# A change to a kernel

A Trainium2 kernel in raw Bass. Each change is traced through the code before it is run; then its result is given, and at the end why.

## The inputs

From the reference program:

~~~python
kernel_name = 'mk_gnn_preln_d4_gnn_r8_1b7988'
~~~

The reference program's inputs, by name, type and shape:

~~~text
x: float32 [6250, 128]
src: int32 [106250]
dst: int32 [106250]
edge_attr_128: float32 [106250, 128]
L0_gnn_W: float32 [128, 128]
L0_gnn_a: float32 [256]
L1_gnn_W1_w: float32 [128, 128]
L1_gnn_W1_b: float32 [128]
L1_gnn_W2_w: float32 [128, 128]
L1_gnn_W2_b: float32 [128]
L1_gnn_Watt_w: float32 [128, 128]
L1_gnn_Watt_b: float32 [128]
L1_gnn_a: float32 [256, 1]
L2_gnn_W_pre: float32 [128, 128]
L2_gnn_b_pre: float32 [128]
L2_gnn_W_conv: float32 [3, 128, 128]
L2_gnn_b_conv: float32 [3, 128]
L2_gnn_W_upd: float32 [3, 256, 128]
L2_gnn_b_upd: float32 [3, 128]
L3_gnn_W_f: float32 [384, 128]
L3_gnn_b_f: float32 [128]
L3_gnn_W_s: float32 [384, 128]
L3_gnn_b_s: float32 [128]
~~~

## The kernel

This version passes the check below. Parts that the changes do not touch are left out, as marked.

~~~python
from contextlib import ExitStack
import concourse.bass as bass
from concourse import mybir
F32 = mybir.dt.float32
BF16 = mybir.dt.bfloat16
I32 = mybir.dt.int32
ALU = mybir.AluOpType
ACT = mybir.ActivationFunctionType
AX = mybir.AxisListType
RMAX = bass.bass_isa.ReduceOp.max
P = 128
N = 6250
E = 106250
D = 128
BLKS = -(-N // P)
TAIL = N - (BLKS - 1) * P
NB = BLKS + 3
# ... lines 18 to 21 left out
PADKEY = BLKS * P
U = 4
RING = 4
ARING = 10
TILES = 880
BATCHES = TILES // U
PITCH = TILES + 1
ROWS = -(-E // P)
CHUNKS = -(-TILES // P)
# ... lines 31 to 37 stand in the diff
SR = 4
# ... lines 39 to 44 stand in the diff
    def peeled(s):
        if load is None:
            step(s, s % ring)
        else:
            step(s, s % ring, load.words(s, 1)[0] if load.lag <= s < count + load.lag else None)
    head = head or -(-max(lag, 1) // ring)
    for s in range(head * ring):
        peeled(s)
    if count > head * ring:
        with eng.Fori(head, count // ring) as i:
            words = load.words(i * ring, ring) if load else None
            for r in range(ring):
                step(i * ring + r, r, *([words[r]] if load else []))
    for s in range(count, count + lag):
        peeled(s)
class BlockWords:
    def __init__(self, nc, eng, table, lag):
        self.nc, self.eng, self.table, self.lag = nc, eng, table, lag
    def words(self, s, n):
        return self.nc.values_load_multi_w_load_instructions(
            self.table[0:1, bass.ds(s - self.lag, n)], engines=[self.eng.engine], min_val=0, max_val=0x3F3F3F3F,
            skip_runtime_bounds_check_because="a word holds four numbers below 64")[1]
    def blocks(self, word):
        return [self.nc.s_assert_within(
            self.eng.snap((word >> (8 * k)) & 63), 0, BLKS - 1,
            skip_runtime_bounds_check_because="a tile's block is counted over BLKS - 1 blocks") for k in range(U)]
def past(s, lag):
    return not isinstance(s, int) or s >= lag
def within(s, count):
    return not isinstance(s, int) or s < count
def hold_wait(eng, passed):
    eng.sem_inc(passed, 1)
def gnn(nc, io, out):
    with ExitStack() as ctx:
        def sb(name, shape, dt=F32):
            return ctx.enter_context(nc.sbuf_tensor(name, shape, dt))
# ... lines 81 to 83 left out
        def sem(name):
            in_use.append(nc.alloc_semaphore(name=name))
            return in_use[-1]
        def release():
            nc.clear_and_free_semaphores(list(in_use))
            in_use.clear()
            nc.all_engine_barrier()
        slab_x = sb("slab_x", [P, SLAB])
        slab_h = sb("slab_h", [P, SLAB])
# ... lines 93 to 107 stand in the diff
        ones = sb("ones", [P, P])
        stats = sb("stats", [P, 4, NB])
        by_src = {"idx": sb("src_idx", [P, TILES], I32), "lo": sb("src_lo", [P, TILES]),
                  "words": sb("src_words", [1, BATCHES], I32), "same": sb("src_same", [P, TILES])}
# ... lines 112 to 117 stand in the diff
        sorted_dst = dram("sorted_dst", [P, PITCH * REC])
        pairs = dram("pairs", [ROWS + 1, 2 * P], I32)
        tab0 = dram("tab0", [NB * P, W_ATT])
        tab1 = dram("tab1", [NB * P, W_ATT])
        tab2 = [dram(f"tab2_{n}", [NB * P, D]) for n in range(3)]
        tab3 = dram("tab3", [NB * P, 2 * D])
        weights, biases = {}, {}
        for name, width in (("l0", W_ATT), ("l1", W_ATT), ("l1w2", D), ("pre", D), ("td", 2 * D), ("ts", 2 * D),
                            ("edge", 2 * D)) + tuple((f"{k}{n}", D) for n in range(3) for k in ("agg", "own")):
# ... lines 127 to 130 left out
        def constants():
            made = sem("c_made")
            with nc.Block() as block:
                @block.gpsimd
                def _(pool):
                    pool.memset(ident[:], 0.0).then_inc(made, 1)
# ... lines 137 to 141 left out
                    pool.iota(part[:], pattern=[[0, 1]], base=0, channel_multiplier=1,
                              allow_small_or_imprecise_dtypes=True)
                    pool.wait_ge(made, 4)
                    pool.affine_select(out=ident[:], in_=ident[:], compare_op=ALU.not_equal, fill=1.0, base=0,
                                       pattern=[[-1, P]], channel_multiplier=1).then_inc(made, 1)
                    pool.affine_select(out=tri[:], in_=tri[:], compare_op=ALU.is_gt, fill=0.0, base=0,
                                       pattern=[[1, P]], channel_multiplier=-1).then_inc(made, 1)
                @block.vector
# ... lines 150 to 158 stand in the diff
            return {"record": home[:, 0:COLS * REC].rearrange("p (c w) -> p c w", w=REC),
                    "slot": home[:, COLS * REC:COLS * (REC + 1)].bitcast(I32),
                    "key": col(0).bitcast(I32), "nbr": col(1).bitcast(I32), "blk": col(2), "mask": col(3),
                    "scan": col(4), "pos": col(5), "int": col(6).bitcast(I32), "int2": col(7).bitcast(I32),
                    "mask2": col(6), "scan2": col(7)}
        cnt = sb("cnt", [P, 64])
        base = sb("base", [P, 64])
        start = sb("start", [P, 4])
        start_i = sb("start_i", [P, 2], I32)
        bucket = sb("bucket", [P, 8])
        part = sb("part", [P, 1])
# ... lines 170 to 173 left out
        def place_edges(tag, key_in, nbr_in, home, table, order, with_loops, scatter_of=None):
            v = sort_views(home)
            loaded, ready, chain = sem(f"{tag}_loaded"), sem(f"{tag}_ready"), sem(f"{tag}_chain")
            counted, placed, summed = sem(f"{tag}_counted"), sem(f"{tag}_placed"), sem(f"{tag}_summed")
            picked = sem(f"{tag}_picked")
            cleared, masked, passed = sem(f"{tag}_cleared"), sem(f"{tag}_masked"), sem(f"{tag}_passed")
            listed, numbered = sem(f"{tag}_listed"), sem(f"{tag}_numbered")
# ... lines 181 to 185 left out
            with ExitStack() as local, nc.Block() as block:
# ... lines 187 to 191 left out
                def _(sp):
# ... lines 193 to 221 left out
                    sp.dma_start(table[:, 0:TILES * REC], fill).then_inc(cleared, 16)
                    sp.wait_ge(cleared, 16)
                @block.vector
                def _(dve):
                    count = [0]
                    def link(ins):
                        count[0] += 1
                        ins.then_inc(chain, 1)
                        dve.wait_ge(chain, count[0])
# ... lines 231 to 249 left out
                        link(dve.tensor_tensor(v["mask"], v["key"], v["nbr"], ALU.is_equal))
                        link(dve.scalar_tensor_tensor(rec[:, :, 2], v["mask"], -1000.0, rec[:, :, 1],
                                                      ALU.mult, ALU.add))
# ... lines 253 to 263 left out
                    def count_step(s, r):
                        if past(s, 2):
                            dve.wait_ge(masked, s - 1)
                        dve.tensor_scalar(v[("mask", "pos")[r]], v["blk"], lane[:, bass.ds(s, 1)], 0.0,
                                          ALU.is_equal, ALU.add, accum_out=cnt[:, bass.ds(s, 1)]).then_inc(masked, 1)
# ... lines 269 to 294 left out
                    dve.tensor_tensor(start[0:BUCKETS, 0:1], number(4), number(1), ALU.mult).then_inc(counted, 1)
# ... lines 296 to 313 left out
                                      start[0:BUCKETS, 1:2], None, ALU.is_ge)
                    dve.tensor_scalar(v["mask"][0:BUCKETS, 0:TILES - COLS], tile_no[0:BUCKETS, COLS:TILES],
                                      start[0:BUCKETS, 1:2], None, ALU.is_ge).then_inc(counted, 1)
                    dve.wait_ge(summed, 5 if with_loops else 4)
                    link(dve.tensor_copy(base[:, 0:BUCKETS], bas[:, 0:BUCKETS]))
                    tb = rows2[:, 0:TILES]
                    dve.tensor_copy(tb[:, 0:512], til[:, 0, :])
                    link(dve.tensor_copy(tb[:, 512:TILES], til[:, 1, 0:TILES - 512]))
# ... lines 322 to 331 stand in the diff
                    for k in range(1, U):
                        link(dve.tensor_single_scalar(quad[:, :, k], quad[:, :, k], 8 * k, ALU.logical_shift_left))
                        link(dve.tensor_tensor(order["words"][:, :], order["words"][:, :], quad[:, :, k],
                                               ALU.bitwise_or))
                    def place_pair(i):
                        done = i * 6 + BUCKETS
                        pair = [(i * 2 + u, v[("mask", "mask2")[u]], v[("scan", "scan2")[u]]) for u in range(2)]
                        for u, (b, mask, scan) in enumerate(pair):
# ... lines 340 to 343 left out
                        for u, (b, mask, scan) in enumerate(pair):
                            dve.wait_ge(masked, done + 1 + u)
                            dve.tensor_tensor_scan(scan, mask, mask, base[:, bass.ds(b, 1)],
                                                   ALU.add, ALU.max).then_inc(masked, 1)
                        for u, (b, mask, scan) in enumerate(pair):
                            dve.wait_ge(masked, done + 3 + 2 * u)
                            hold_wait(dve, passed)
                            dve.copy_predicated(v["pos"], mask.bitcast(I32), scan).then_inc(masked, 1)
# ... lines 352 to 360 left out
                def _(pe):
# ... lines 362 to 381 left out
                    pe.wait_ge(counted, 5 if with_loops else 4)
# ... lines 383 to 393 left out
                def _(pool):
# ... lines 395 to 398 left out
                    if with_loops:
                        pool.wait_ge(chain, 3)
# ... lines 401 to 413 left out
        def scatter(pool, tag, home, table, first=0, count=COLS // SU):
            v = sort_views(home)
            staged, passed = sem(f"{tag}_staged"), sem(f"{tag}_passed")
# ... lines 417 to 419 left out
            def step(s, r):
                if within(s, count):
                    if past(s, SR):
                        pool.wait_ge(sent[r], ((s - r) // SR) * (16 * SU) if isinstance(s, int)
                                     else (s - r) * (16 * SU // SR))
                    pool.tensor_copy(scatter_rec[:, r, :],
                                     record[:, bass.ds(s * (SU * REC) + first * SU * REC, SU * REC)])
                    pool.tensor_copy(scatter_slot[:, r, :], v["slot"][:, bass.ds(s * SU + first * SU, SU)]
                                     ).then_inc(staged, 1)
                if past(s, 1):
                    before = (r - 1) % SR
                    pool.wait_ge(staged, s)
                    hold_wait(pool, passed)
                    for k in range(SU):
                        pool.indirect_dma_start(
                            out=target,
                            out_offset=bass.IndirectOffsetOnAxis(ap=scatter_slot[:, before, k:k + 1], axis=0),
                            in_=scatter_rec[:, before, k * REC:(k + 1) * REC], in_offset=None
                        ).then_inc(sent[before], 16)
# ... lines 439 to 448 left out
        def load_source_order():
# ... lines 450 to 457 left out
            with ExitStack() as local, nc.Block() as block:
                ends = [local.enter_context(nc.psum_tensor(f"ls_end{i}", [P, 1024], F32)) for i in range(2)]
# ... lines 460 to 521 left out
        def load_weights(pool_program=None):
# ... lines 523 to 530 left out
            with ExitStack() as local, nc.Block() as block:
                beside(block, pool_program)
                ps = [local.enter_context(nc.psum_tensor(f"w_ps{i}", [P, 512], F32)) for i in range(5)]
# ... lines 534 to 592 left out
                    def link(ins):
                        count[0] += 1
                        ins.then_inc(chain, 1)
                        dve.wait_ge(chain, count[0])
# ... lines 597 to 614 left out
        def dense(tag, sources, mats, bias, width, target=None, target2=None, table=None, relu=False,
# ... lines 616 to 626 left out
            with ExitStack() as local, nc.Block() as block:
# ... lines 628 to 631 left out
                def _(act):
                    def step(s, r):
                        if within(s, DBATCHES):
                            if past(s, 2):
                                act.wait_ge(turned, s - 1)
                            for i, src in enumerate(sources):
                                last = act.activation(stage[r][:, i, :, :], src[:, bass.ds(s * DB, DB), :], ACT.Copy)
                            last.then_inc(staged, 1)
                        if past(s, 1):
                            q = s - 1
                            act.wait_ge(turned, q + 1)
                            if past(s, 3):
                                act.wait_ge(produced, q - 1)
                            act.activation(tsb[1 - r], tp[1 - r][:, 0:ns * DB, :], ACT.Copy).then_inc(copied, 1)
                    steps(act, DBATCHES, 2, 1, step)
                @block.tensor
                def _(pe):
                    def step(s, r):
                        if within(s, DBATCHES):
                            pe.wait_ge(staged, s + 1)
                            if past(s, 2):
                                pe.wait_ge(copied, s - 1)
                            for i in range(ns):
                                for u in range(DB):
                                    last = pe.transpose(tp[r][:, i * DB + u, :], stage[r][:, i, u, :], ident[:])
                            last.then_inc(turned, 1)
                        if past(s, 1):
                            q = s - 1
                            pe.wait_ge(copied, q + 1)
                            if past(s, 3):
                                pe.wait_ge(evacuated, q - 1)
                            for u in range(DB):
                                for i in range(ns):
                                    last = pe.matmul(op[1 - r][:, u, 0:width], tsb[1 - r][:, i * DB + u, :],
                                                     mats[i][:, :], start=(i == 0), stop=(i == ns - 1))
                            last.then_inc(produced, 1)
                    steps(pe, DBATCHES, 2, 1, step)
                @block.vector
                def _(dve):
                    def step(q, r):
# ... lines 672 to 677 left out
                        for dst, at, w in halves:
                            if bias is None:
                                last = dve.tensor_copy(dst, op[r][:, :, at:at + w])
                            else:
                                last = dve.tensor_tensor(dst, op[r][:, :, at:at + w],
                                                         bias[:, at:at + w].unsqueeze(1).to_broadcast([P, DB, w]),
                                                         ALU.add)
                        if relu:
                            last.then_inc(added, 1)
                            dve.wait_ge(added, q + 1)
                            last = dve.tensor_scalar(halves[0][0], halves[0][0], 0.0, None, ALU.max)
                        if own_column is not None:
                            last = dve.tensor_tensor(own[:, bass.ds(q * DB, DB)], op[r][:, :, own_column],
                                                     bias[:, own_column:own_column + 1].to_broadcast([P, DB]),
                                                     ALU.add)
                        last.then_inc(evacuated, 1)
                    steps(dve, DBATCHES, 2, 0, step)
                if table is not None:
                    trows = table.rearrange("(b p) f -> p b f", p=P)
                    @block.sync
                    def _(sp):
                        def step(q, r):
                            sp.wait_ge(evacuated, q + 1)
                            src = oring[r] if target is None else target[:, bass.ds(q * DB, DB), :]
                            sp.dma_start(trows[:, bass.ds(q * DB, DB), :], src).then_inc(stored[r], 16)
# ... lines 703 to 705 left out
        def gathers(pool, tag, sources, freed, ring=RING):
            staged, passed = sem(f"{tag}_staged"), sem(f"{tag}_passed")
            def step(s, r):
                if within(s, BATCHES):
                    if past(s, ring):
                        for table, idx, stage, place, got in sources:
                            pool.wait_ge(got[r], (s // ring if isinstance(s, int) else (s - r) // ring) * (16 * U))
                    for table, idx, stage, place, got in sources:
                        last = pool.tensor_copy(stage[:, r, :], idx[:, bass.ds(s * U, U)])
                    last.then_inc(staged, 1)
                if past(s, 1):
                    q, before = s - 1, (r - 1) % ring
                    if past(s, ring + 1):
                        pool.wait_ge(freed, q - (ring - 1))
                    pool.wait_ge(staged, q + 1)
                    hold_wait(pool, passed)
                    for k in range(U):
                        for table, idx, stage, place, got in sources:
                            pool.indirect_dma_start(
                                out=place[:, before, k, :], out_offset=None, in_=table,
                                in_offset=bass.IndirectOffsetOnAxis(ap=stage[:, before, k:k + 1], axis=0)
                            ).then_inc(got[before], 16)
            steps(pool, BATCHES, ring, 1, step, head=2)
        def arrived(eng, got, s, r, per):
# ... lines 730 to 773 stand in the diff
                        block_of = load.blocks(word) if past(s, 4) else None
                        if within(s, BATCHES):
                            lo = order["lo"][:, bass.ds(s * U, U)].unsqueeze(2).to_broadcast([P, U, P])
# ... lines 777 to 855 stand in the diff
                            pe.wait_ge(copied, q + 1)
                            if past(s, 5):
                                pe.wait_ge(merged, (q - 1) * U)
                            for k in range(U):
# ... lines 860 to 875 stand in the diff
                            if past(s, 3):
                                act.wait_ge(turned, q - 1)
# ... lines 878 to 894 stand in the diff
            ring = rows[:, 0:RING * U * D].rearrange("p (r k f) -> p r k f", r=RING, k=U)
            hot = [rows2[:, r * U * P:(r + 1) * U * P].rearrange("p (k e) -> p k e", k=U) for r in range(2)]
            with ExitStack() as local, nc.Block() as block:
                op = [local.enter_context(nc.psum_tensor(f"{tag}_o{r}", [P, U, D], F32)) for r in range(2)]
                got = [sem(f"{tag}_got{r}") for r in range(RING)]
                @block.gpsimd
                def _(pool):
                    gathers(pool, tag, [(table, by_dst["idx"], stage_idx, ring, got)], mixed)
                @block.vector
                def _(dve):
                    dve.memset(sums, 0.0).then_inc(cleared, 1)
                    dve.wait_ge(cleared, 1)
                    load = BlockWords(nc, dve, by_dst["words"], 2)
                    def step(s, r, word):
                        r = r % 2
                        if past(s, 2):
                            dve.wait_ge(mixed, s - 1)
                        block_of = load.blocks(word) if past(s, 2) else None
                        for k in range(U):
                            if within(s, BATCHES):
                                last = dve.tensor_scalar(hot[r][:, k, :], lane[:],
                                                         by_dst["noloop"][:, bass.ds(s * U + k, 1)], None,
                                                         ALU.is_equal)
                                if k == U - 1:
                                    last.then_inc(hot_ready, 1)
                            if past(s, 2):
                                q = s - 2
                                acc = sums[:, bass.ds(block_of[k], 1), :].rearrange("p b f -> p (b f)")
                                dve.wait_ge(merged, q * U + k)
                                dve.tensor_tensor(acc, acc, op[r][:, k, :], ALU.add).then_inc(merged, 1)
                    steps(dve, BATCHES, RING, 2, step, load)
                @block.tensor
                def _(pe):
                    def step(s, r4):
                        r = r4 % 2
                        pe.wait_ge(hot_ready, s + 1)
                        arrived(pe, got, s, r4, 16 * U)
                        if past(s, 2):
                            pe.wait_ge(merged, (s - 1) * U)
                        for k in range(U):
                            last = pe.matmul(op[r][:, k, :], hot[r][:, k, :], ring[:, r4, k, :], start=True, stop=True)
                        last.then_inc(mixed, 1)
                    steps(pe, BATCHES, RING, 0, step)
        def gated(tag, table, edge_rows, own_gate, own_core, sums):
            hot_ready, turned, copied, joined = (sem(f"{tag}_{n}") for n in ("hot", "turned", "copied", "joined"))
            projected = sem(f"{tag}_projected")
            logged, split, gate_ready, sent = (sem(f"{tag}_{n}") for n in ("logged", "split", "gate", "sent"))
            mixed, merged, cleared, chain = (sem(f"{tag}_{n}") for n in ("mixed", "merged", "cleared", "chain"))
            ring = rows[:, :].rearrange("p (r k f) -> p r k f", r=RING, k=U)
# ... lines 944 to 947 left out
            def work(n):
                pos[0] += n
                assert pos[0] <= SLAB
                return home[:, pos[0] - n:pos[0]]
            tiles4 = lambda a: a.rearrange("p (k e) -> p k e", k=U)
# ... lines 953 to 961 left out
            with ExitStack() as local, nc.Block() as block:
                tp = [local.enter_context(nc.psum_tensor(f"{tag}_t{r}", [P, U, P], F32)) for r in range(2)]
# ... lines 964 to 976 left out
                def _(sp):
                    def step(s, r):
                        if past(s, RING):
                            sp.wait_ge(joined, s - (RING - 1))
                        first = nc.values_load_multi_w_load_instructions(
                            by_dst["edge"][0:1, bass.ds(s * U, U)], engines=[sp.engine], min_val=0, max_val=E - P,
                            skip_runtime_bounds_check_because="the first edges are clamped to E - P")[1]
                        for k in range(U):
                            sp.dma_start(ering[:, r, k, :], edge_rows[bass.ds(first[k], P), :]
                                         ).then_inc(edge_got[r], 16)
# ... lines 987 to 999 left out
                        def merge(*tiles):
                            for k in tiles if past(s, 5) else ():
                                acc = sums[:, bass.ds(block_of[k], 1), :].rearrange("p b f -> p (b f)")
                                dve.wait_ge(merged, (s - 5) * U + k)
                                dve.tensor_tensor(acc, acc, op[1 - r][:, k, :], ALU.add).then_inc(merged, 1)
# ... lines 1005 to 1031 left out
                def _(pe):
                    load = BlockWords(nc, pe, by_dst["words"], 1)
                    def step(s, r4, word):
# ... lines 1035 to 1060 left out
                        if past(s, 3):
# ... lines 1062 to 1065 left out
                            for k in range(U):
                                last = pe.matmul(op[c][:, k, :], hot[(r4 - 3) % RING][:, k, :], core[c][:, k, :],
# ... lines 1068 to 1071 left out
                def _(act):
                    act.preload_act_table_set("natural_log_exp_and_others")
                    def step(s, r4):
# ... lines 1075 to 1089 left out
                        if past(s, 2) and within(s, BATCHES + 2):
                            q = s - 2
                            act.wait_ge(joined, q + 1)
                            if past(s, 4):
                                act.wait_ge(mixed, q - 1)
                            act.activation(soft[r], both[r], ACT.Abs).then_inc(chain, 1)
                            act.wait_ge(chain, q * 2 + 1)
                            act.activation(soft[r], soft[r], ACT.Exp, scale=-1.0).then_inc(chain, 1)
                            act.wait_ge(chain, q * 2 + 2)
                            act.activation(soft[r], soft[r], ACT.Ln, bias=1.0).then_inc(logged, 1)
                    steps(act, BATCHES, RING, 3, step)
        def by_node(tag, program, pool_program=None, act_program=None):
            chain = sem(f"{tag}_chain")
            with nc.Block() as block:
                @block.vector
                def _(dve):
                    count = [0]
                    def link(ins):
                        count[0] += 1
                        ins.then_inc(chain, 1)
                        dve.wait_ge(chain, count[0])
# ... lines 1111 to 1118 left out
        own = sb("own", [P, NB])
        maxima = sb("maxima", [P, BLKS])
        node = sb("node", [P, 4, BLKS])
# ... lines 1122 to 1147 left out
        topped, overall, scaled = sem("topped"), sem("overall"), sem("scaled")
        prod = blocks(slab_a)
        def finish1(dve, link):
            dve.tensor_reduce(node[:, 0, 0:1], maxima[:], AX.X, ALU.max).then_inc(topped, 1)
            dve.wait_ge(overall, 1)
            link(dve.tensor_scalar(node[:, 1, :], maxima[:], node[:, 0, 1:2], None, ALU.subtract))
            dve.wait_ge(scaled, 1)
            link(dve.tensor_tensor(node[:, 3, :], weight, node[:, 2, :], ALU.mult))
            link(dve.tensor_scalar(node[:, 3, :], node[:, 3, :], 1e-9, None, ALU.add))
            link(dve.reciprocal(node[:, 3, :], node[:, 3, :]))
            link(dve.tensor_tensor(node[:, 3, :], node[:, 3, :], node[:, 2, :], ALU.mult))
            link(dve.tensor_tensor(message, message, spread_out(node[:, 3, :]), ALU.mult))
            link(dve.memset(prod, 0.0))
            link(dve.tensor_tensor(live(prod), live(h_v), message, ALU.mult))
        def overall_max(pool):
            pool.wait_ge(topped, 1)
            pool.partition_all_reduce(node[:, 0, 1:2], node[:, 0, 0:1], P, RMAX).then_inc(overall, 1)
# ... lines 1165 to 1171 stand in the diff
            first = [True]
            def link1(ins):
                if first[0]:
                    first[0] = False
                    ins.then_inc(diff, 1)
                    return
                link(ins)
            finish1(dve, link1)
# ... lines 1180 to 1206 left out
        written, summed3 = sem("written"), sem("summed3")
        with nc.Block() as block:
            @block.vector
            def _(dve):
                dve.tensor_tensor(x_v, x_v, sums2, ALU.add).then_inc(summed3, 1)
# ... lines 1212 to 1247 left out
~~~

## The check

Each version is built for the chip and then run in the instruction-level simulator with its race detector on. The run must end, and the outputs must be finite and agree with the reference within bounds. A version can fail by a data race, a semaphore race, a deadlock, NaN or inf, wrong values, a read of memory that it has not written, or a refusal by the build. The simulator fills memory that was never written with NaN and refuses most reads of bytes that still belong to an earlier tile. The race detector takes semaphore waits and drains, with what follows from them, as order. Queue order serves between TensorE's matmuls and transposes, except in the row-tile case below; on another engine it does not order a compute instruction's write after an earlier compute instruction's read, whatever the distance. It also counts as data races, when nothing orders them, two engines on one PSUM bank and 32-partition quadrant, reads included; two matmuls from different row tiles of one tiling mode into one bank and quadrant; and two Pool instructions in which different Q7 cores both read or both write the same 16 partitions, the cores being counted from each operand's start partition. A wait on an engine's compute instruction covers its earlier compute instructions. Most reads of SBUF or PSUM bytes last written under another tensor's name are refused, padding included.

## Change 1, to the kernel above

~~~diff
--- before.py
+++ after.py
@@ -31,7 +31,7 @@
 ONCE = ROWS * P - E
 assert ROWS + BLKS - 1 <= TILES and ROWS + BLKS + PADS // P <= PITCH and BATCHES % RING == BATCHES % ARING == BUCKETS % 2 == 0
 REC = 4
-FAR = -1.0e30
+MASKED = -1.0e34
 FLOOR = -1.0e28
 SLOPE = 0.2
 SU = 8
@@ -39,6 +39,7 @@
 BESIDE = (COLS // SU - 20, 4, 8, 8)
 SLAB = NB * 131 + 36
 W_ATT = 131
+RINGS = RING * U * 3 * D
 DB = 2
 DBATCHES = NB // DB
 def steps(eng, count, ring, lag, step, load=None, head=None):
@@ -93,15 +94,14 @@
         slab_acc = sb("slab_acc", [P, SLAB])
         slab_a = sb("slab_a", [P, SLAB])
         slab_b = sb("slab_b", [P, SLAB])
-        rings = sb("rings", [P, RING * U * 3 * D])
+        rings = sb("rings", [P, RINGS])
         rows, rows2 = rings[:, 0:RING * U * 2 * D], rings[:, RING * U * 2 * D:]
         def blocks(slab, width=D, n=NB):
             return slab[:, 0:n * width].rearrange("p (b f) -> p b f", f=width)
         x_v, h_v = blocks(slab_x), blocks(slab_h)
         ident = sb("ident", [P, P])
-        quarter = sb("quarter", [P, P])
         ident_bf = sb("ident_bf", [P, P], BF16)
-        far_bf = sb("far_bf", [P, P], BF16)
+        masked_bf = sb("masked_bf", [P, P], BF16)
         tri = sb("tri", [P, P])
         lane = sb("lane", [P, P])
         lane_bf = sb("lane_bf", [P, P], BF16)
@@ -112,6 +112,9 @@
         by_dst = {"idx": sb("dst_idx", [P, TILES], I32), "lo": sb("dst_lo", [P, TILES]),
                   "words": sb("dst_words", [1, BATCHES], I32), "same": sb("dst_same", [P, TILES]),
                   "noloop": sb("dst_noloop", [P, TILES]), "edge": sb("dst_edge", [P, TILES], I32)}
+        by_src["block"], by_dst["block"] = (
+            rings[:, RINGS - (n + 1) * TILES // 2:RINGS - n * TILES // 2].bitcast(BF16) for n in range(2))
+        assert ARING * U * W_ATT <= RINGS - TILES
         stage_idx = sb("stage_idx", [P, ARING, U], I32)
         stage_edge = sb("stage_edge", [P, RING, U], I32)
         sorted_src = dram("sorted_src", [P, PITCH * REC])
@@ -150,9 +153,8 @@
                 def _(dve):
                     dve.memset(ones[:], 1.0)
                     dve.wait_ge(made, 5)
-                    dve.tensor_scalar(quarter[:], ident[:], 0.25, None, ALU.mult)
                     dve.tensor_copy(ident_bf[:], ident[:])
-                    dve.tensor_scalar(far_bf[:], ident[:], 0.25 * FAR, None, ALU.mult)
+                    dve.tensor_scalar(masked_bf[:], ident[:], MASKED, None, ALU.mult)
         def sort_views(home):
             work = slab_b
             col = lambda n: work[:, n * COLS:(n + 1) * COLS]
@@ -322,10 +324,10 @@
                     dve.memset(order["same"][:, 0:1], 0.0)
                     link(dve.tensor_tensor(order["same"][:, 1:TILES], tb[:, 1:TILES], tb[:, 0:TILES - 1],
                                            ALU.is_equal))
-                    if with_loops:
-                        link(dve.tensor_scalar(order["same"][:, :], order["same"][:, :], 1.0, -FAR,
-                                               ALU.subtract, ALU.mult))
-                    tbi = rows2[0:1, TILES:2 * TILES].bitcast(I32)
+                    link(dve.tensor_scalar(order["same"][:, :], order["same"][:, :], 1.0, -FLOOR,
+                                           ALU.subtract, ALU.mult))
+                    dve.tensor_copy(order["block"], tb)
+                    tbi = slab_h[0:1, 3400:3400 + TILES].bitcast(I32)
                     link(dve.tensor_copy(tbi, tb[0:1, :]))
                     quad = tbi.rearrange("p (b k) -> p b k", k=U)
                     link(dve.tensor_copy(order["words"][:, :], quad[:, :, 0]))
@@ -730,44 +732,57 @@
             ring = len(got)
             eng.wait_ge(got[r], (s // ring + 1) * per if isinstance(s, int) else (s - r) // ring * per + per)
         def attention(tag, table, order, own, sums, floor_at_zero, maxima=None):
-            mask_ready, scored, leaky = sem(f"{tag}_mask"), sem(f"{tag}_scored"), sem(f"{tag}_leaky")
-            positive, passed = sem(f"{tag}_positive"), sem(f"{tag}_dve_passed")
+            mask_ready, scored, topped = sem(f"{tag}_mask"), sem(f"{tag}_scored"), sem(f"{tag}_topped")
             shift, chain, probs = sem(f"{tag}_shift"), sem(f"{tag}_chain"), sem(f"{tag}_probs")
-            turned, copied, mixed = sem(f"{tag}_turned"), sem(f"{tag}_copied"), sem(f"{tag}_mixed")
-            merged, cleared = sem(f"{tag}_merged"), sem(f"{tag}_cleared")
+            larger, turned, copied = sem(f"{tag}_larger"), sem(f"{tag}_turned"), sem(f"{tag}_copied")
+            mixed, merged, cleared = sem(f"{tag}_mixed"), sem(f"{tag}_merged"), sem(f"{tag}_cleared")
+            dropped = sem(f"{tag}_dropped")
+            own_turned, own_laid, own_wide = (sem(f"{tag}_own_{n}") for n in ("turned", "laid", "wide"))
             ring = rings[:, 0:ARING * U * W_ATT].rearrange("p (r k f) -> p r k f", r=ARING, k=U)
             at = [0]
             def work(n):
                 at[0] += n
+                assert at[0] <= SLAB
                 return slab_b[:, at[0] - n:at[0]]
             tiles4 = lambda a: a.rearrange("p (k e) -> p k e", k=U)
+            one_hot = slab_b[0:NB, 0:TILES]
+            own_rows = slab_b[0:NB, 1024:1024 + P]
+            steep = [tiles4(work(U * P)) for _ in range(2)]
+            flat = [tiles4(work(U * P)) for _ in range(2)]
+            prob_t = [tiles4(work(U * P)) for _ in range(2)]
             mask = [tiles4(work(U * P // 2).bitcast(BF16)) for _ in range(2)]
-            score = [tiles4(work(U * P)) for _ in range(2)]
-            prob = [tiles4(work(U * P)) for _ in range(2)]
-            prob_t = [tiles4(work(U * P)) for _ in range(2)]
+            own_of, run, peak = work(TILES), work(TILES + 1), work(TILES + 1)
             top = [work(U) for _ in range(2)]
-            run = [work(U + 1) for _ in range(5)]
+            most = [work(U) for _ in range(2)]
+            by_steep = [work(U) for _ in range(2)]
+            by_flat = [work(U) for _ in range(2)]
             drop = [work(U) for _ in range(2)]
-            minus = [work(U) for _ in range(2)]
             decay = [work(U) for _ in range(5)]
-            op0 = ALU.mult if floor_at_zero else ALU.add
             lanes_bf = lane_bf[:].unsqueeze(1).to_broadcast([P, U, P])
             K = 4
             with ExitStack() as local, nc.Block() as block:
                 xp = [local.enter_context(nc.psum_tensor(f"{tag}_x{r}", [P, U, P], F32)) for r in range(2)]
-                tp = local.enter_context(nc.psum_tensor(f"{tag}_t", [P, U, P], F32))
+                tp = [local.enter_context(nc.psum_tensor(f"{tag}_t{r}", [P, U, P], F32)) for r in range(2)]
                 op = [local.enter_context(nc.psum_tensor(f"{tag}_o{r}", [P, U, 256], F32)) for r in range(2)]
                 got = [sem(f"{tag}_got{r}") for r in range(ARING)]
+                wide = [x.rearrange("p k e -> p (k e)") for x in xp]
                 @block.gpsimd
                 def _(pool):
                     gathers(pool, tag, [(table, order["idx"], stage_idx, ring, got)], mixed, ARING)
                 @block.vector
                 def _(dve):
+                    dve.tensor_scalar(one_hot, order["block"][0:NB, :], part[0:NB, :], None, ALU.is_equal)
+                    dve.wait_ge(own_turned, 1)
+                    dve.tensor_copy(own_rows, tp[0][0:NB, 0, :]).then_inc(own_laid, 1)
                     dve.memset(sums, 0.0)
                     if maxima is not None:
-                        dve.memset(maxima, FAR)
-                    dve.memset(run[4], 0.0).then_inc(cleared, 1)
-                    dve.wait_ge(cleared, 1)
+                        dve.memset(maxima, FLOOR)
+                    dve.memset(peak[:, 0:1], 0.0)
+                    dve.memset(run[:, 0:1], 0.0).then_inc(cleared, 1)
+                    dve.wait_ge(own_wide, 1)
+                    dve.tensor_copy(own_of[:, 0:512], wide[0])
+                    dve.tensor_copy(own_of[:, 512:TILES], wide[1][:, 0:TILES - 512]).then_inc(cleared, 1)
+                    dve.wait_ge(cleared, 2)
                     load = BlockWords(nc, dve, order["words"], 4)
                     def step(s, rr, word):
                         r = rr % 2
@@ -777,79 +792,84 @@
                             if past(s, 2):
                                 dve.wait_ge(scored, s - 1)
                             dve.tensor_tensor(mask[r], lanes_bf, lo, ALU.not_equal).then_inc(mask_ready, 1)
-                        if past(s, 4):
-                            dve.wait_ge(mixed, s - 3)
+                        if past(s, 2) and within(s, BATCHES + 2):
+                            dve.wait_ge(probs, s - 1)
+                            dve.tensor_tensor(steep[r], steep[r], flat[r], ALU.max).then_inc(larger, 1)
                         def merge(k):
                             if not past(s, 4):
                                 return
                             q = s - 4
                             acc = sums[:, bass.ds(block_of[k], 1), :].rearrange("p b f -> p (b f)")
+                            if k == 0:
+                                dve.wait_ge(mixed, q + 1)
                             dve.wait_ge(merged, q * U + k)
                             if maxima is not None:
                                 dve.tensor_copy(maxima[:, bass.ds(block_of[k], 1)],
-                                                run[(rr - 4) % 5][:, k + 1:k + 2])
+                                                peak[:, bass.ds(q * U + k + 1, 1)])
                             dve.scalar_tensor_tensor(acc, acc, decay[(rr - 4) % 5][:, k:k + 1],
                                                      op[r][:, k, 0:D + 1], ALU.mult, ALU.add).then_inc(merged, 1)
                         if not (past(s, 1) and within(s, BATCHES + 1)):
                             for k in range(U):
                                 merge(k)
                             return
+                        q, c = s - 1, 1 - r
+                        batch = lambda a, first=0: a[:, bass.ds(q * U + first, U)]
+                        now, own_now = batch(peak, 1), batch(own_of)
+                        dve.wait_ge(scored, q + 1)
+                        dve.tensor_reduce(top[c], xp[c][:], AX.X, ALU.max).then_inc(topped, 1)
                         merge(0)
-                        q, c, now, before = s - 1, 1 - r, (rr - 1) % 5, (rr - 2) % 5
-                        same = order["same"][:, bass.ds(q * U, U)]
-                        def link(ins, n):
-                            ins.then_inc(chain, 1)
-                            return q * K + n
-                        dve.wait_ge(positive, q + 1)
-                        hold_wait(dve, passed)
-                        for k in range(U):
-                            last = dve.tensor_tensor_reduce(
-                                out=score[c][:, k, :], in0=xp[c][:, k, :], in1=score[c][:, k, :], scale=1.0,
-                                scalar=FLOOR, op0=ALU.add, op1=ALU.max, accum_out=top[c][:, k:k + 1])
-                        last.then_inc(leaky, 1)
-                        carried = link(dve.tensor_copy(run[now][:, 0:1], run[before][:, U:U + 1]), 1)
+                        dve.wait_ge(topped, q + 1)
+                        dve.tensor_tensor_scan(batch(run, 1), batch(order["same"]), top[c],
+                                               run[:, bass.ds(q * U, 1)], ALU.add, ALU.max).then_inc(chain, 1)
                         merge(1)
-                        dve.wait_ge(leaky, q + 1)
-                        dve.wait_ge(chain, carried)
-                        scanned = link(dve.tensor_tensor_scan(run[now][:, 1:U + 1], same, top[c], run[now][:, 0:1],
-                                                              op0, ALU.max), 2)
+                        dve.wait_ge(chain, q * K + 1)
+                        dve.tensor_tensor(most[c], batch(run, 1), own_now, ALU.add).then_inc(chain, 1)
                         merge(2)
-                        dve.wait_ge(chain, scanned)
+                        dve.wait_ge(chain, q * K + 2)
+                        if floor_at_zero:
+                            dve.tensor_scalar(now, most[c], 0.0, None, ALU.max).then_inc(chain, 1)
+                        else:
+                            dve.scalar_tensor_tensor(now, most[c], SLOPE, most[c], ALU.mult, ALU.max
+                                                     ).then_inc(chain, 1)
+                        merge(3)
+                        dve.wait_ge(chain, q * K + 3)
                         if past(s, 3):
                             dve.wait_ge(probs, q - 1)
-                        kept = link(dve.tensor_tensor(drop[c], run[now][:, 0:U], same, op0), 3)
-                        dve.tensor_scalar(minus[c], run[now][:, 1:U + 1], -(1.0 - SLOPE), None, ALU.mult
-                                          ).then_inc(shift, 1)
-                        merge(3)
-                        dve.wait_ge(chain, kept)
-                        link(dve.tensor_tensor(drop[c], drop[c], run[now][:, 1:U + 1], ALU.subtract), 4)
+                        dve.tensor_tensor(by_steep[c], own_now, now, ALU.subtract)
+                        dve.scalar_tensor_tensor(by_flat[c], own_now, SLOPE, now, ALU.mult, ALU.subtract
+                                                 ).then_inc(shift, 1)
+                        dve.tensor_tensor(drop[c], batch(peak), now, ALU.subtract).then_inc(dropped, 1)
+                        dve.wait_ge(dropped, q + 1)
+                        dve.tensor_scalar(drop[c], drop[c], 0.0, None, ALU.min).then_inc(chain, 1)
                     steps(dve, BATCHES, ARING, 4, step, load)
                 @block.tensor
                 def _(pe):
-                    load = BlockWords(nc, pe, order["words"], 0)
-                    def step(s, rr, word):
+                    pe.transpose(tp[0][0:NB, 0, :], own[:, 0:NB], ident[:]).then_inc(own_turned, 1)
+                    pe.wait_ge(own_laid, 1)
+                    pe.matmul(wide[0], own_rows, one_hot[:, 0:512], start=True, stop=True)
+                    pe.matmul(wide[1][:, 0:TILES - 512], own_rows, one_hot[:, 512:TILES], start=True, stop=True
+                              ).then_inc(own_wide, 1)
+                    pe.wait_ge(cleared, 2)
+                    def step(s, rr):
                         r = rr % 2
                         if within(s, BATCHES):
-                            block_of = load.blocks(word)
                             pe.wait_ge(mask_ready, s + 1)
                             arrived(pe, got, s, rr, 16 * U)
                             if past(s, 2):
-                                pe.wait_ge(leaky, s - 1)
+                                pe.wait_ge(probs, s - 1)
                             for k in range(U):
-                                pe.matmul(xp[r][:, k, :], mask[r][:, k, :], far_bf[:], start=True, stop=False)
-                                pe.matmul(xp[r][:, k, :], ring[:, rr, k, D + 1:D + 2].to_broadcast([P, P]),
-                                          quarter[:], start=False, stop=False)
-                                last = pe.matmul(xp[r][:, k, :], quarter[:],
-                                                 own[:, bass.ds(block_of[k], 1)].to_broadcast([P, P]),
-                                                 start=False, stop=True)
+                                pe.matmul(xp[r][:, k, :], mask[r][:, k, :], masked_bf[:], start=True, stop=False)
+                                last = pe.matmul(xp[r][:, k, :],
+                                                 ring[:, rr, k, D + 1:D + 2].to_broadcast([P, P]),
+                                                 ident[:], start=False, stop=True)
                             last.then_inc(scored, 1)
                         if past(s, 2) and within(s, BATCHES + 2):
                             q = s - 2
-                            pe.wait_ge(probs, q + 1)
-                            if past(s, 3):
-                                pe.wait_ge(copied, q)
+                            pe.wait_ge(larger, q + 1)
+                            if past(s, 4):
+                                pe.wait_ge(copied, q - 1)
                             for k in range(U):
-                                last = pe.transpose(tp[:, k, :], prob[r][:, k, :], ident[:])
+                                last = pe.transpose(tp[r][:, k, :], steep[r][:, k, :], ident[:])
                             last.then_inc(turned, 1)
                         if past(s, 3):
                             q, c = s - 3, 1 - r
@@ -860,16 +880,17 @@
                                 last = pe.matmul(op[c][:, k, 0:D + 1], prob_t[c][:, k, :],
                                                  ring[:, (rr - 3) % ARING, k, 0:D + 1], start=True, stop=True)
                             last.then_inc(mixed, 1)
-                    steps(pe, BATCHES, ARING, 3, step, load)
+                    steps(pe, BATCHES, ARING, 3, step)
                 @block.scalar
                 def _(act):
                     def step(s, rr):
                         r = rr % 2
-                        if within(s, BATCHES):
-                            act.wait_ge(scored, s + 1)
-                            if past(s, 2):
-                                act.wait_ge(probs, s - 1)
-                            act.activation(score[r], xp[r][:], ACT.Relu, scale=4.0).then_inc(positive, 1)
+                        if past(s, 2):
+                            q = s - 2
+                            act.wait_ge(turned, q + 1)
+                            if past(s, 4):
+                                act.wait_ge(mixed, q - 1)
+                            act.activation(prob_t[r], tp[r][:], ACT.Copy).then_inc(copied, 1)
                         if past(s, 1) and within(s, BATCHES + 1):
                             q, c = s - 1, 1 - r
                             act.wait_ge(shift, q + 1)
@@ -878,17 +899,12 @@
                             if past(s, 6):
                                 act.wait_ge(merged, (q - 4) * U)
                             for k in range(U):
-                                act.activation(prob[c][:, k, :], score[c][:, k, :], ACT.Exp,
-                                               bias=minus[c][:, k:k + 1], scale=1.0 - SLOPE)
+                                act.activation(steep[c][:, k, :], xp[c][:, k, :], ACT.Exp,
+                                               bias=by_steep[c][:, k:k + 1])
+                                act.activation(flat[c][:, k, :], xp[c][:, k, :], ACT.Exp,
+                                               bias=by_flat[c][:, k:k + 1], scale=SLOPE)
                             act.wait_ge(chain, (q + 1) * K)
-                            act.activation(decay[(rr - 1) % 5], drop[c], ACT.Exp, scale=1.0 - SLOPE
-                                           ).then_inc(probs, 1)
-                        if past(s, 2):
-                            q = s - 2
-                            act.wait_ge(turned, q + 1)
-                            if past(s, 4):
-                                act.wait_ge(mixed, q - 1)
-                            act.activation(prob_t[r], tp[:], ACT.Copy).then_inc(copied, 1)
+                            act.activation(decay[(rr - 1) % 5], drop[c], ACT.Exp).then_inc(probs, 1)
                     steps(act, BATCHES, ARING, 2, step)
         def spread(tag, table, sums):
             hot_ready, mixed, merged, cleared = (sem(f"{tag}_{n}") for n in ("hot", "mixed", "merged", "cleared"))
@@ -1165,7 +1181,7 @@
         def exp_scale(act):
             act.wait_ge(overall, 1)
             act.wait_ge(chain_of_f1[0], 1)
-            act.activation(node[:, 2, :], node[:, 1, :], ACT.Exp, scale=1.0 - SLOPE).then_inc(scaled, 1)
+            act.activation(node[:, 2, :], node[:, 1, :], ACT.Exp).then_inc(scaled, 1)
         chain_of_f1 = [None]
         diff = sem("diff")
         def finish1_wrapped(dve, link):
~~~

### Trace

1. Hunks in order.
- `FAR` becomes `MASKED = -1.0e34`, and `RINGS` = 4·4·3·128 = 6144 is added.
- `quarter` goes and `far_bf` becomes `masked_bf`.
- `block` views are placed at the end of `rings`.
- Constants: `masked_bf` is built from `ident`.
- `place_edges`: `same` is always turned additive, `order["block"]` is written, and `tbi` moves to `slab_h[0:1, 3400:4280]`.
- `attention` setup: new semaphores, `slab_b` layout, a second `tp`, and an own-score prologue.
- DVE step: batch maximum, scan, peak, two biases, drop, and a `max` of two exponentials.
- PE step: two matmuls per tile instead of three, and a transpose of `steep`.
- ACT step: copy first, then two `Exp` per tile and the decay.
- `exp_scale` loses its 0.8.

2. Does `block` collide with the gather ring? The views span 5704:6144 and 5264:5704 fp32 columns, 880 BF16 each. The ring takes 10·4·131 = 5240, below 5264, as the assert says. `tb` is rings 4096:4976. `spread` has hot tiles at 4096:5120 and a ring at 0:2048. All are disjoint. Block numbers up to 48 are exact in BF16. `tb` holds them, since `words` comes from it, and it is linked before the copy. The next `link` covers the unlinked copy. Closed on the printed lines; where `dense`, `load_weights` and `gated` keep all their scratch is left out.

3. `tbi` in `slab_h`: is something live there? The old place, rings 4976:5856, would overwrite the block views, so the move matters. It is written and read in a linked chain on partition 0. Whether `home`, a concurrent `scatter_of` home or `fill` covers these columns is decided in omitted lines. It stays a residual risk.

4. `slab_b` total: steep 1024, flat 2048, prob_t 3072, masks 3584, own_of 4464, run 5345, peak 6226, five pairs of four columns 6266, decay 6286. This is below 6848. `one_hot` (0:880) lies in steep and `own_rows` (1024:1152) in flat[0]. The first ACT write there follows `shift`, which DVE issues after `own_wide`, so PE has finished reading.

5. PSUM: xp 2 banks, tp 2, op 2·(4·256·4 B) = 4 banks; total 8 of 8. It fits, and no printed PSUM tensor outlives its own block.

6. Prologue. PE transposes own [128,52] into tp[0][0:52,0,:] and increments `own_turned`. DVE waits, copies, and increments `own_laid`, which also covers `one_hot`. PE multiplies own_rows [52,128] by one_hot [52,512] and [52,368], giving own_of[p,t] = own[p, block[t]]. DVE waits `own_wide`, copies, and raises `cleared` to 2. PE waits `cleared` 2 before writing xp again. No bank is shared unordered. Are blocks 49 to 51 of `own` finite, since zero times NaN would spread? `dense` writes all 26·2 = 52 blocks. Its source initialisation is left out, but it transposes those blocks too.

7. Values. The mask product gives -1e34 off the node's lane, and the second matmul adds the gathered row's score along edges. exp(leaky(x) − now) equals max(exp(x − now), exp(0.2x − now)), matching `by_steep` and `by_flat` with `scale=SLOPE`. `same` is 0 within a block and −1e28 at a change. An empty row starts at max(0 − 1e28, −1e34) = −1e28. Even after 49 changes it is about −5e29, far above MASKED. With now = −2e27 the exponents are about −1e34 and −2e33, both giving 0. On real edges both exponents are at most 0, so nothing overflows.

8. Decay: can exp overflow when the peak falls at a new block? `drop` is peak before minus now, possibly +2e27, but `ALU.min` with 0 caps it. Decay 1 then multiplies a zeroed accumulator. At the first real edge it is exp(−2e27) = 0. Closed. With the zero floor, max(leaky(m),0) = max(m,0) as written. `maxima` now holds true leaky peaks instead of 1.25 times them, so removing the 0.8 agrees.

9. DVE chain: increments are scan, most, now, final minimum, so K = 4. Batch 0 waits 1, 2, 3 and batch 50 waits 201, 202, 203. ACT waits 204 there. `topped` orders reduce before scan, and `dropped` orders the in-place minimum. run[q·4] came from the previous scan, already waited. peak[q·4 : q·4+4] is previous or waited data. No same-engine hazard relies on queue order. `top`, `most`, `by_*` and `drop` are reused two batches later, behind the chain waits and `probs` q−1.

10. Cross-engine reuse at s=50. PE writes xp[0] after `probs` 49, so batch 48's exponentials are done. DVE's reduction of it preceded `shift`, and so preceded them. DVE writes steep[0] after `probs` 49, and PE transposes after `larger` 49. tp[0] is free after `copied` 47 (batch 46). ACT overwrites steep[1] and flat[1] after `turned` 48, which follows batch 47's `larger`. prob_t[0] waits `mixed` 47. decay slot 4 for batch 49 waits merged (49−4)·4 = 180, covering batch 44. op[1] waits merged 184, batches up to 45. Different engines on xp, tp and op meet only through these waits.

11. Does ACT's new order, copy before exponential, deadlock? At s=50 it needs `turned` 49. PE needs mask 51 and `probs` 49, then `larger` 49. DVE gives mask and `larger` at the start of step 50 from scored 49 and `probs` 49, which ACT's step 49 gave. DVE then needs scored 50 and `mixed` 47, from PE step 49; its `shift` releases ACT. PE's `mixed` 48 needs batch 47 copied at ACT step 49. No cycle.

12. Ends. At s=0 only mask and xp run; at s=1 DVE starts batch 0 on zeroed run and peak. At s=220 batch 219 is exponentiated. At s=221 DVE waits `probs` 220 and issues `larger` 220, ACT copies it, PE mixes at 222, and merges end at 223. PE's `steps` has no load, and `step(s, rr)` matches that path.

13. Legality. DVE reads PSUM through one operand at a time. Pool and DMA never touch PSUM. `tensor_scalar` of BF16 with fp32 pointer `part` is allowed, since the Trainium skill's DVE page on scalar operands says each is read at its own dtype. The transpose of 52 columns outputs partitions 0:52.

14. No fault follows from the printed lines. The riskiest new access is `tbi` in `slab_h`, whose neighbours are omitted. Within attention it is the overlay of `one_hot` and `own_rows` on steep and flat, closed by `dve.wait_ge(own_wide, 1)` before any `shift`. The forecast is a pass.

Verdict before the run: it passes the check (chance of passing: 77 in 100).

### Result

The version passed the check. It also gave the right result on a Trainium2 chip.

## Why change 1 passed

A near version failed with a data race:

~~~text
RaceCondition: Single-core race (core 0)
WRITE(maxima) without proper synchronization with prior op WRITE(maxima) which is DVE instruction #3796, but this WRITE is only synchronized with DVE instructions through #3795.
Prior Instruction I-6650 : DVE TensorCopy out=[dt.float32@maxima_set:R[DVE_tmp_6655][[49, 128], [1, 1]]] in=[dt.float32@slab_b_set+5346:[[6848, 128], [1, 1]]] 
Current Instruction I-6668 : DVE TensorCopy out=[dt.float32@maxima_set:R[DVE_tmp_6675][[49, 128], [1, 1]]] in=[dt.float32@slab_b_set+5347:[[6848, 128], [1, 1]]] 
~~~

From that version to this one:

~~~diff
--- before.py
+++ after.py
@@ -801,10 +801,10 @@
                             q = s - 4
                             acc = sums[:, bass.ds(block_of[k], 1), :].rearrange("p b f -> p (b f)")
+                            if k == 0:
+                                dve.wait_ge(mixed, q + 1)
+                            dve.wait_ge(merged, q * U + k)
                             if maxima is not None:
                                 dve.tensor_copy(maxima[:, bass.ds(block_of[k], 1)],
                                                 peak[:, bass.ds(q * U + k + 1, 1)])
-                            if k == 0:
-                                dve.wait_ge(mixed, q + 1)
-                            dve.wait_ge(merged, q * U + k)
                             dve.scalar_tensor_tensor(acc, acc, decay[(rr - 4) % 5][:, k:k + 1],
                                                      op[r][:, k, 0:D + 1], ALU.mult, ALU.add).then_inc(merged, 1)
~~~

The easiest place to break is `merge`, which DVE interleaves with the softmax chain. `maxima` is written at a run-time block, so two neighbouring copies may name the same column. What orders them is `dve.wait_ge(merged, q * U + k)`, placed before the copy. The previous merge ends in `scalar_tensor_tensor(...).then_inc(merged, 1)`, issued after its own `maxima` copy, and a wait on a compute instruction covers the engine's earlier compute instructions.

The near version kept the same waits but put the copy above them. The message's sources, `slab_b_set+5346` and `+5347`, are `peak` columns 1 and 2, since `peak` starts at 5345: batch 0, k = 0 and k = 1, at s = 4. Between those copies DVE waited for `mixed` 1, `merged` 0 and `topped` 4. The last covers only the `tensor_reduce` issued just before the first copy, likely #3795, so #3796 stayed open. In the passing order the second copy waits for `merged` 1, which covers it.

The deciding rule, that DVE queue order does not order two writes, comes from the message. The skill pages give stale reads after a same-engine write, but no measurement of this write-after-write pair. The near version on a chip: not run.

The trace in hindsight. The forecast was right. Steps 9 to 12 decided it, with the counts of `chain`, `probs`, `turned`, `mixed` and `merged`. Step 9 says "No same-engine hazard relies on queue order", which holds, but it never tests the `maxima` copies, the pair that the near version shows to be fragile; step 10 uses `merged` only for `decay` and `op`. Steps 2, 3 and 6 rested partly on left-out lines: scratch in other phases, what shares `slab_h` with `tbi`, and the source initialisation behind `own` blocks 49 to 51. The passing check settles those doubts for the simulator, and the correct chip result agrees.

To carry over. When waits are moved into an interleaved DVE helper that writes at a run-time index, check that each such write comes after a wait covering the previous call's write, not only after a wait on an instruction issued before it.
